# A change to a kernel

A Trainium2 kernel in raw Bass. Each change is traced through the code before it is run; then its result is given, and at the end why.

## The inputs

From the reference program:

~~~python
kernel_name = 'mk_conv_preact_d2_conv_nchw64_r2_44e20b'
~~~

The reference program's inputs, by name, type and shape:

~~~text
x: float32 [2, 32, 48, 48]
L0_conv_W1: float32 [16, 32]
L0_conv_b1: float32 [16]
L0_conv_a1: float32 [1]
L0_conv_W2: float32 [16, 32]
L0_conv_b2: float32 [16]
L0_conv_a2: float32 [1]
L0_conv_Wa: float32 [32, 32]
L0_conv_ba: float32 [32]
L0_conv_aa: float32 [1]
L0_conv_Wd: float32 [32, 32, 3, 3]
L0_conv_bd: float32 [32]
~~~

## The kernel

This version passes the check below. Parts that the changes do not touch are left out, as marked.

~~~python
from contextlib import ExitStack
import concourse.bass as bass
import concourse.mybir as mybir
import numpy as np
F32 = mybir.dt.float32
F32R = mybir.dt.float32r
ALU = mybir.AluOpType
ACT = mybir.ActivationFunctionType
AX = mybir.AxisListType
B, C, H, W = 2, 32, 48, 48
CR = C // 2
Q = H * W
HL, WL = H // 2, W // 2
L = HL * WL
HALF = L // 2
ROWS = 8
CHUNK = ROWS * W
NCH = Q // CHUNK
QUARTER = Q // 4
REFQ = L // 4
# ... lines 21 to 23 left out
TPC = 3
JW = W // TPC
NT = B * NCH * TPC
NG = B * NCH
LAG = 3
FILL = TPC * LAG
KP = WL + 1
PT = (HL + 2) * KP + 2
KROWS = 5
KB = 5
KEYS = [KROWS * KP] * 4 + [(HL - 4 * KROWS) * KP]
ZT = [1, 2, 3, 4, 5, 0]
P0, P1, P2, P3, P4, P5, PAIR0 = 0, 3, 6, 9, 12, 15, (18, 21)
DOWN0, UP5 = 24, 27
NTILES = 30
SLOT = [P0, P1, P2, P3, P4, P5]
# ... lines 40 to 53 stand in the diff
IM2COL = len(SHIFTS) + 3
# ... lines 55 to 82 stand in the diff
    return NSUMS * b + SUMS[name] + SUMS_EVERY[name] * jb + 1
# ... lines 84 to 95 stand in the diff
    with ExitStack() as ctx:
        def sb(name, shape, dt=F32):
            return ctx.enter_context(nc.sbuf_tensor(name, shape, dt))
        def pb(name, shape):
            return ctx.enter_context(nc.psum_tensor(name, shape, F32))
        def sem(name):
            return ctx.enter_context(nc.semaphore(name))
        def sems(name, n=B):
            return [sem(f"{name}{i}") for i in range(n)]
        ident = sb("ident", [128, 128])
# ... lines 106 to 115 stand in the diff
        comb1 = sb("comb1", [128, C])
# ... lines 117 to 124 stand in the diff
        bd6 = sb("bd6", [128, 1])
        bnst = sb("bnst", [128, 2, 6])
        bnst2 = sb("bnst2", [128, NCH, 6])
        mv2 = sb("mv2", [128, 4])
        mv = sb("mv", [128, 2])
        gm = [sb(f"gm{b}", [128, 4]) for b in range(B)]
        nt = sb("nt", [128, NTILES, PT])
        ys = sb("ys", [128, KB, CHUNK])
        ek = [sb(f"ek{b}", [128, KB, 128]) for b in range(B)]
# ... lines 134 to 138 left out
        mr = sb("mr", [128, 2, CHUNK], F32R)
        wh = [sb(f"wh{b}", [128, L], F32R) for b in range(B)]
        wl = [sb(f"wl{b}", [128, L], F32R) for b in range(B)]
        wr = [sb(f"wr{b}", [128, L], F32R) for b in range(B)]
        negm = sb("negm", [128, 2])
        psm = sb("psm", [128, 2])
        rps = sb("rps", [128, 2])
        wim = sb("wim", [128, L])
        wim8 = sb("wim8", [128, L])
        nrm = sb("nrm", [96, 12])
# ... lines 149 to 155 stand in the diff
            x2 = tmp("x2", [128, REFQ])
            slanted = tmp("slanted", [128, 2, HALF])
            mimg = tmp("mimg", [96, BLOCKS * CHUNK + 2])
            wimg = tmp("wimg", [96, L + 2 * (WL + 1)])
            sq = tmp("sq", [96, L + 2 * (WL + 1)])
            sv = tmp("sv", [96, L])
            emb = tmp("emb", [128, HL * KP])
        xd = sb("xd", [128, Q])
        zn = sb("zn", [W, C, H])
# ... lines 165 to 172 left out
        s_par = sem("params_in")
        s_wdin = sem("output_weights_in")
        s_cos = sem("cos_in")
        s_cosl = sem("cos_split")
        s_d1h = sem("cosine_w_high")
        s_x4 = sems("x_in")
        s_xin = sems("residual_x_in")
        s_mim = sems("match_im2col_in", NCH)
        s_wim = sems("ref_im2col_in")
        s_out = sem("stored")
# ... lines 183 to 195 stand in the diff
        s_x3 = sems("three_copies_in")
        s_xh = sems("three_copies_high")
        s_xl = sems("three_copies_split")
        s_sv = sems("squares_of_three_rows")
        s_sqp = sems("squares_pool")
        s_slant = sem("slanted")
        s_sign = sem("slope_signs")
        s_zero = sem("operands_zeroed")
        s_wd = sem("output_weights_signed")
        s_down0 = sems("row_after_shifted_in", TPC)
        s_up5 = sems("row_before_shifted_in", TPC)
        s_var = sems("variance")
        s_root = sems("inverse_root")
        s_x2 = sems("ref_x")
        s_xres = sems("x_plus_bias")
        s_mf = sem("misc_full")
        s_free = {"act": sem("misc_emptied_act"), "dve": sem("misc_emptied_dve")}
        s_mblk = sems("match_blocks")
        s_dup = sems("match_blocks_doubled")
        s_wimg = sems("ref_image")
        s_mimg = sems("match_image")
        s_sq = sems("squares")
# ... lines 218 to 220 left out
        s_w = sems("keys_ready")
        s_splith = sem("query_high")
        s_split = sem("query_split")
        s_sc = sem("scores")
        s_mx = sem("max")
        s_ex = sem("exp")
        s_rec = sem("inverse_sum")
        s_pn = sem("softmax")
        s_add = sem("row_sums")
        s_zt = sem("sums_turned")
        s_ys = sem("sums_copied")
        s_mb = sem("taps_block_done")
        s_fin = sem("x1_chunk")
        s_var2 = sems("variance2")
        s_root2 = sems("inverse_root2")
        s_x1out = sems("x1_stored")
        s_xr = sems("residual_in")
        s_nb = sem("negative_constants")
        s_xd = sems("x1_normalised")
        block = ctx.enter_context(nc.Block())
# ... lines 241 to 247 stand in the diff
            who, count = emptied(misc_no[name, b, i])
            eng.wait_ge(s_free[who], count)
        def group(eng, name, b, i):
            n = misc_no[name, b, i]
            eng.wait_ge(s_mf, n + 1)
            return bank(n)
        def strided(ap, start, *dims):
            return bass.AP(ap.tensor, ap.offset + start, [list(ap.ap[0])] + [list(d) for d in dims])
        def place_free(eng):
            eng.wait_ge(s_mf, misc_no["ek", B - 1, 1] + 1)
            for t in range(NCH):
                eng.wait_ge(s_mim[t], 16 * IM2COL * B)
            eng.wait_ge(s_wim[B - 1], 16 * IM2COL)
        def perform(jobs, handlers):
            for name, b, i in jobs:
                if name in handlers:
                    handlers[name](b, i)
# ... lines 265 to 271 left out
        def keys_at(tile, row, n, shift=0):
            at = (row + 1) * KP + 1 + shift
            return nt[:, tile, at:at + n]
        def chunk_rows(src, t, col=0, width=W):
            return strided(src, W * t + col, (W * NCH, ROWS), (1, width))
        def by_column_group(chunk):
            return strided(chunk, 0, (JW, ROWS), (JW * ROWS, TPC), (1, JW))
        def in_column_groups(src, t):
            return strided(src, CHUNK * t, (W, ROWS), (JW, TPC), (1, JW))
        def turned(bank, rows, col=0, width=W):
            return strided(bank[0:rows, :], 1 + col, (GP, ROWS), (1, width))
        @block.sync
# ... lines 284 to 291 stand in the diff
            def load_copies(b):
                if b:
                    sp.wait_ge(s_xl[b - 1], 2)
                for k in range(3):
                    sp.dma_start(x3f[C * k:C * (k + 1), :],
                                 x[b].rearrange("c h w -> c (h w)")).then_inc(s_x3[b], 16)
            def im2col(image, at, row, size, full, last, cols, done):
                pitch = image.shape[1]
                for k, (dx, n) in enumerate(SHIFTS):
# ... lines 301 to 303 left out
                    sp.dma_start(dst, src).then_inc(done, 16)
                if last is None:
                    return
                at = at + 2 * row + SHIFTS[2][0]
                src = image[64:64 + CR, at:at + size]
                for n in range(3):
                    sp.dma_start(last[CR * n:CR * (n + 1), cols], src).then_inc(done, 16)
            def ref_patches(b):
                sp.wait_ge(s_const, 6)
                sp.wait_ge(s_wimg[b], 1)
                if b:
                    sp.wait_ge(s_w[b - 1], 2)
                im2col(wimg, 1, WL, L, wim, wim8, slice(0, L), s_wim[b])
# ... lines 317 to 323 left out
            def output_weights():
                sp.wait_ge(s_wdin, 1)
# ... lines 326 to 333 left out
            def row_after(b):
                for jb in range(TPC):
                    sp.wait_ge(s_pn, TPC * NCH * b + jb + 1)
                    if b:
                        sp.wait_ge(s_add, sums_done(b - 1, "z5", jb))
                    sp.dma_start(nt[0:128 - JW, DOWN0 + jb, :], nt[JW:128, P0 + jb, :]).then_inc(s_down0[jb], 16)
            def row_before(b):
                for jb in range(TPC):
                    sp.wait_ge(s_pn, TPC * (NCH * (b + 1) - 1) + jb + 1)
                    if b:
# ... lines 344 to 361 stand in the diff
            for b in range(B):
                if b:
                    row_before(b)
                sp.wait_ge(s_fin, 4 * NCH * (b + 1))
                sp.dma_start(x1_copy[b], x1(b)).then_inc(s_x1out[b], 16)
                sp.wait_ge(s_x1out[b], 16)
                place_free(sp)
                pairs = x1_copy[b].rearrange("(p t) (h w) -> t h p w", t=2, w=W)
                for t in range(2):
                    dst = xr[b][H * t:H * (t + 1), :].rearrange("h (p w) -> h p w", w=W)
                    sp.dma_start(dst, pairs[t]).then_inc(s_xr[b], 16)
            for b in range(B):
                for i in range(2):
                    wait_emptied(sp, "d2", b, i)
# ... lines 376 to 379 left out
            sp.wait_ge(s_out, 16 * 4 * B)
        @block.gpsimd
        def _(pool):
            chain = [0]
            def link(ins):
                chain[0] += 1
                ins.then_inc(pool_chain, 1)
                pool.wait_ge(pool_chain, chain[0])
            link(pool.memset(ident[:, :], 0.0))
            pool.affine_select(out=ident[:, :], in_=ident[:, :], compare_op=ALU.not_equal, fill=1.0, base=0,
                               pattern=[[-1, 128]], channel_multiplier=1).then_inc(s_const, 1)
            pool.memset(ones[:, :], 1.0).then_inc(s_const, 1)
            link(pool.memset(mhalf[:, :], -0.5))
            pool.memset(mimg[:, 0:W + 1], 0.0).then_inc(s_const, 1)
# ... lines 394 to 399 stand in the diff
                pool.wait_ge(s_x4[b], 16 * 4)
                v = x4[b][:, :].rearrange("p (i u j v) -> p i u j v", u=2, j=WL, v=2)
                if b:
                    pool.wait_ge(s_mf, misc_no["conv2", b - 1, 1] + 1)
                link(pool.tensor_tensor(pairs2[:, :].rearrange("p (i u j) -> p i u j", u=2, j=WL), v[:, :, :, :, 0],
# ... lines 405 to 413 left out
            def mean(b, _):
                inverse_root(gm[b][:, :], mhalf[:, :], s_var[b], s_root[b])
            def squares(b, _):
# ... lines 417 to 454 left out
            def wrapped_sums(b, jb):
                for n in (2 * jb, 2 * jb + 1):
                    name, at = ("z5", "z0")[n // TPC], n % TPC
# ... lines 458 to 462 left out
            def row_sums(g, jb):
# ... lines 464 to 472 left out
                elif t == 3:
                    if b and jb == 0:
                        pool.wait_ge(s_zt, KB * (NCH * (b - 1) + 5))
                        pool.memset(nt[:, P1:P5, 0:KP], 0.0).then_inc(s_edge, 1)
# ... lines 477 to 483 left out
                    total(b, "z4", jb, P3 + jb, -1, P4 + jb, 0, P3 + jb, -1, HL)
            def deviation(b, i):
                rows = slice(64 + C * b, 64 + C * (b + 1))
                inverse_root(mv2[rows, :], mhalf[rows, :], s_var2[b], s_root2[b])
# ... lines 488 to 494 stand in the diff
                if s < NT:
                    row_sums(s // TPC, s % TPC)
# ... lines 497 to 513 stand in the diff
                if b == 0:
                    pe.wait_ge(s_comb, 1)
                o = misc("mean", b, 0)
                nc.tensor.matmul(o[:, 0:2], comb[:, :, :].rearrange("p q c -> p (q c)"), mv[:, :], start=True,
                                 stop=True).then_inc(s_mf, 1)
# ... lines 519 to 533 stand in the diff
                nc.tensor.matmul(o[:, 0:1], wsf[0:C, F_WA:F_WA + 4 * C], gm[b][0:C, 0:1], start=True,
                                 stop=True).then_inc(s_mf, 1)
            def conv2(b, i):
                if i == 0:
                    pe.wait_ge(s_wb2[b], 1)
# ... lines 539 to 560 stand in the diff
                o = misc("emb", b, i)
                v = x3[:, HALFQ * i:HALFQ * (i + 1)].rearrange("p (i u j v) -> p i u j v", u=2, j=WL, v=2)
                for n in range(4):
                    at = C * (3 - n)
                    last = nc.tensor.matmul(o[:, 0:HALF], wsta[:, at:at + 128], v[:, :, n // 2, :, n % 2],
                                            start=n == 0, stop=n == 3)
                last.then_inc(s_mf, 1)
            def embed_turned(b, i):
                wait_emptied(pe, "emb", b, 1)
                pe.wait_ge(s_wd, 1)
                o = misc("ek", b, i)
                for k, blk in enumerate(range(4) if i == 0 else range(4, 5)):
                    n, at = KEYS[blk], KROWS * KP * blk
                    last = nc.tensor.matmul(o[0:n, 128 * k:128 * (k + 1)], emb[:, at:at + n], wdf[:, :], start=True,
                                            stop=True)
                last.then_inc(s_mf, 1)
            def norm(b, _):
# ... lines 578 to 580 left out
                for n in range(6):
                    last = nc.tensor.matmul(o[0:96, n:n + 1], sv[:, 96 * n:96 * (n + 1)], ones[0:96, 0:1], start=True,
                                            stop=True)
                last.then_inc(s_mf, 1)
            def inverse_norms(b, i):
                pe.wait_ge(s_inv[b], 1)
                o = misc("inorm", b, i)
                for n in range(3):
                    last = nc.tensor.matmul(o[:, 96 * n:96 * (n + 1)],
# ... lines 590 to 592 left out
            def scores(t):
# ... lines 594 to 602 left out
                for n, (m, w) in enumerate(pairs):
                    for i in range(2):
                        last = nc.tensor.matmul(scores_of(t)[:, i, 0:HALF], m[:, k, cols], w[b][:, HALF * i:HALF * (i + 1)],
                                                start=n == 0, stop=n == 3)
                last.then_inc(s_sc, 1)
            def turn(k, blk):
# ... lines 609 to 615 left out
                else:
                    pe.wait_ge(s_ex, FILL)
                place, dr = ((P0, 0), (P1, -1), (P2, -1), (P3, -1), (P4, -1), (PAIR0[b], 0))[i]
                work = [(place + jb, JW * jb + dj, -dj) for jb in range(TPC) for dj in (0, -1, 1)]
                for at, (tile, col, shift) in enumerate(work):
                    last = nc.tensor.matmul(turned(zt[:, m % 2, :], n, col, JW), keys_at(tile, r + dr, n, shift),
                                            ident[:, :], start=at == 0, stop=at == len(work) - 1, is_transpose=True,
                                            skip_group_check=True)
                last.then_inc(s_zt, 1)
            def values(k, blk):
                b, n = k // NCH, KEYS[blk]
                pe.wait_ge(s_ys, KB * k + blk + 1)
# ... lines 628 to 633 stand in the diff
                                 stop=blk == KB - 1).then_inc(s_mb, 1)
            def x1_turned(b, i):
                part = slice(64 + C * b, 64 + C * (b + 1))
                pe.wait_ge(s_xd[b], i + 1)
                o = misc("zn", b, i)
                for k in range(16):
                    at = W * (16 * i + k)
                    last = nc.tensor.transpose(o[0:W, C * k:C * (k + 1)], xd[part, at:at + W], ident[part, part])
                last.then_inc(s_mf, 1)
            def cosine_w(b, i):
                pe.wait_ge(s_cos, 16)
                wait_emptied(pe, "zn", b, 2)
                o = misc("d1", b, i)
                for k in range(8):
                    c = 16 * i + 2 * k
                    last = nc.tensor.matmul(o[0:2 * H, W * k:W * (k + 1)], zn[:, c:c + 2, :].rearrange("w c h -> w (c h)"),
                                            cosm[0:W, 0:W], start=True, stop=True)
                last.then_inc(s_mf, 1)
            def cosine_h(b, i):
                pe.wait_ge(s_cosl, 1)
                wait_emptied(pe, "d1", b, i)
                o = misc("d2", b, i)
                cols = slice(CHUNK * i, CHUNK * (i + 1))
                for n, (lhs, rhs) in enumerate(((cosh, d1h), (cosh, d1l), (cosl, d1h))):
                    last = nc.tensor.matmul(o[0:2 * H, 0:CHUNK], lhs[:, :], rhs[:, cols], start=n == 0, stop=n == 2)
                last.then_inc(s_mf, 1)
            handlers = {"mean": mean, "bias_2": bias_2, "bias_1": bias_1, "bias_a": bias_a, "conv2": conv2, "conv1": conv1,
                        "emb": embed, "ek": embed_turned, "norm": norm,
                        "inorm": inverse_norms, "zn": x1_turned, "d1": cosine_w, "d2": cosine_h}
            perform(before, handlers)
            scores(0)
            for s in range(steps):
# ... lines 666 to 677 stand in the diff
                    values(k, 0)
                    turn(k, 2)
# ... lines 680 to 686 stand in the diff
                if k >= 0 and j == 2:
                    values(k, 3)
            values(NG - 1, 4)
            perform(behind, handlers)
        @block.scalar
        def _(act):
            def zeros():
                act.wait_ge(s_const, 2)
                def zero(dst, done):
                    shape = list(dst.shape)
                    one = strided(ones[0:shape[0], :], 0, *[(0, n) for n in shape[1:]])
                    nc.scalar.activation(dst, one, ACT.Copy, scale=0.0).then_inc(done, 1)
# ... lines 699 to 708 stand in the diff
                    act.wait_ge(s_mf, misc_no["emb", b - 1, 1] + 1)
                cols = slice(HALFQ * i, HALFQ * (i + 1))
                nc.scalar.activation(x3[:, cols], x3f[:, cols], ACT.Copy).then_inc(s_xh[b], 1)
            def ninth_taps(b, _):
                act.wait_ge(s_const, 6)
                act.wait_ge(s_mimg[b], 1)
                at = 1 + 2 * CHUNK + SHIFTS[2][0]
                for n in range(3):
                    nc.scalar.dma_start(v2[CR * n:CR * (n + 1), 0:CHUNK],
                                        mimg[64:64 + CR, at:at + CHUNK]).then_inc(s_mim[0], 16)
            def residual(b, _):
# ... lines 720 to 722 left out
                nc.scalar.activation(v2[part, :], v2[part, :], ACT.Identity, bias=bd6[part, 0:1]).then_inc(s_xres[b], 1)
            def slant(name, b, i, rows, which):
                o = group(act, name, b, i)
                k = convs.index((name, b, i))
                wait_emptied(act, ("bias_1", "bias_2", "bias_a")[which], b, 0)
# ... lines 728 to 734 stand in the diff
                k = g % 2
                act.wait_ge(s_mim[i], 16 * IM2COL * (b + 1))
                if g == 0:
                    act.wait_ge(s_zero, 3)
                if g >= 2:
                    act.wait_ge(s_sc, TPC * (g - 1))
# ... lines 741 to 744 left out
            def squares(b, _):
# ... lines 746 to 760 left out
            def exp(t):
# ... lines 762 to 767 left out
                nc.scalar.activation(strided(nt[:, tile_of(g, jb), :], KP + 1, (KP * HL // 2, 2), (KP, HL // 2), (1, WL)),
                                     strided(scores_of(t)[:, 0, :], 0, (512, 2), (WL, HL // 2), (1, WL)), ACT.Exp,
                                     bias=negm[:, t % 2:t % 2 + 1], accum_out=psm[:, t % 2:t % 2 + 1]).then_inc(s_ex, 1)
            def softmax(t):
                k = t % 2
                act.wait_ge(s_rec, t + 1)
                tile = nt[:, tile_of(t // TPC, t % TPC), KP + 1:KP + KP * HL]
                nc.scalar.activation(tile, tile, ACT.Copy, scale=rps[:, k:k + 1]).then_inc(s_pn, 1)
# ... lines 776 to 784 left out
            def cosine_w(b, i):
                if b and i == 0:
                    act.wait_ge(s_mf, misc_no["d2", b - 1, 1] + 1)
                o = group(act, "d1", b, i)
                nc.scalar.activation(d1h[:, CHUNK * i:CHUNK * (i + 1)], o[0:2 * H, 0:CHUNK], ACT.Copy).then_inc(s_d1h, 1)
            handlers = {"xh": x3_high, "ninth": ninth_taps, "residual": residual, "conv2": lambda b, i: slant("conv2", b, i, 96, 1),
# ... lines 791 to 794 left out
            for r in (2, 3):
                src = x[0].rearrange("c h w -> c (h w)")
                nc.scalar.dma_start(x4[0][C * r:C * (r + 1), :],
                                    src[:, QUARTER * r:QUARTER * (r + 1)]).then_inc(s_x4[0], 16)
            nc.scalar.dma_start(par[0:96, :], params[0:96, :]).then_inc(s_par, 16)
            nc.scalar.dma_start(par[96:128, 0:P_A1], params[0:C, 0:P_A1]).then_inc(s_par, 16)
            nc.scalar.dma_start(par[96:128, P_A1:NP], params[96:128, P_A1:NP]).then_inc(s_par, 16)
# ... lines 802 to 816 stand in the diff
            chain = [0]
            def link(ins):
                chain[0] += 1
                ins.then_inc(dve_chain, 1)
                dve.wait_ge(dve_chain, chain[0])
            def row_statistics(src, rows, stats, chunks):
                for i in chunks:
                    link(nc.vector.bn_stats(stats[rows, i, :], src[:, CHUNK * i:CHUNK * (i + 1)]))
            def variance(rows, stats, m, var_ready):
                link(nc.vector.bn_aggr(m[rows, 0:2], stats[rows, :, :]))
                nc.vector.tensor_scalar_add(m[rows, 1:2], m[rows, 1:2], GN_EPS).then_inc(var_ready, 1)
            def statistics(b, _):
                dve.wait_ge(s_x4[b], 16 * 4)
                for i in range(2):
                    link(nc.vector.bn_stats(bnst[:, i, :], x4[b][:, HALF * i:HALF * (i + 1)]))
                if b:
                    dve.wait_ge(s_mf, misc_no["mean", b - 1, 0] + 1)
# ... lines 834 to 836 left out
            def mean(b, _):
# ... lines 838 to 844 left out
            def x3_low(b, i):
                dve.wait_ge(s_xh[b], i + 1)
                part, cols = slice(C, 2 * C), slice(HALFQ * i, HALFQ * (i + 1))
                nc.vector.tensor_tensor(x3[part, cols], x3f[part, cols], F(x3[part, cols]),
                                        ALU.subtract).then_inc(s_xl[b], 1)
            def constants():
# ... lines 851 to 853 left out
                nc.vector.tensor_scalar_mul(comb[:, :, :], strided(comb1[:, :], 0, (0, 4), (1, C)), 0.25).then_inc(s_comb, 1)
# ... lines 855 to 857 left out
            def slope_signs():
                dve.wait_ge(s_par, 48)
                link(nc.vector.tensor_scalar(sign[:, :], par[:, P_A1:P_A1 + 3], 1.0, -2.0, ALU.is_gt, ALU.mult))
                nc.vector.tensor_scalar_add(sign[:, :], sign[:, :], 1.0).then_inc(s_sign, 1)
                dve.wait_ge(s_sign, 1)
                link(nc.vector.scalar_tensor_tensor(out=kscale[:, :], in0=sign[:, 0:1], scalar=SOFTMAX_SCALE,
                                                    in1=sign[:, 1:2], op0=ALU.mult, op1=ALU.mult))
                link(nc.vector.tensor_scalar(smask[:, 1, :], mask[:, :], sign[:, 1:2], 0.25, ALU.mult, ALU.mult))
                nc.vector.tensor_scalar_mul(smask[:, 0, :], mask[:, :], sign[:, 0:1]).then_inc(s_smask, 1)
            def weights(b, _):
# ... lines 868 to 884 stand in the diff
                dve.wait_ge(s_root[b], 1)
                root = gm[b][0:96, 3:4]
                nc.vector.tensor_scalar(wsf[:, F_WA:NF].rearrange("p (n c) -> p n c", c=C),
# ... lines 888 to 912 stand in the diff
                nc.vector.memset(strided(image[64:96, :], 1, (row, rows)), 0.0).then_inc(ready, 1)
            def prelu(name, b, i, rows, which, dst):
                k = convs.index((name, b, i))
                o = group(dve, name, b, i)
# ... lines 917 to 923 stand in the diff
                if b and i == 0:
                    dve.wait_ge(s_wim[b - 1], 16 * IM2COL)
                    dve.wait_ge(s_sq[b - 1], 2)
                    dve.wait_ge(s_sqp[b - 1], 1)
                at = WL + 1 + HALF * i
                prelu("conv2", b, i, 96, 1, wimg[:, at:at + HALF].rearrange("p (h w) -> p h w", w=WL))
                if i == 1:
                    wait_emptied(dve, "conv2", b, 1)
                    edges(wimg[:, WL:], WL, HL, s_wimg[b])
            def match_image(b, i):
# ... lines 934 to 938 left out
                at = CHUNK + 1 + W * i
                prelu("conv1", b, i, 96, 0, strided(mimg[:, :], at, (CHUNK, NCH), (1, W)))
                if i == ROWS - 1:
                    wait_emptied(dve, "conv1", b, i)
                    n, last = CHUNK - W, CHUNK * (BLOCKS - 1)
# ... lines 944 to 953 left out
            def embed_keys(b, i):
                o = group(dve, "ek", b, i)
                n, first, blocks = (KEYS[0], 0, 4) if i == 0 else (KEYS[4], 4, 1)
# ... lines 957 to 982 left out
            def inverse_sum(t):
                k = t % 2
                dve.wait_ge(s_ex, t + 1)
                nc.vector.reciprocal(rps[:, k:k + 1], psm[:, k:k + 1]).then_inc(s_rec, 1)
# ... lines 987 to 993 left out
            def finish(k, n):
# ... lines 995 to 1000 left out
                rows = ROWS - 1 if si and t == NCH - 1 else ROWS
# ... lines 1002 to 1013 left out
            def x1_normalise(b, i):
# ... lines 1015 to 1020 left out
                rows, cols = x1_rows(b), slice(Q // 3 * i, Q // 3 * (i + 1))
                nc.vector.tensor_scalar(xd[rows, cols], x1(b)[:, cols], mv2[rows, 0:1], mv2[rows, 3:4], ALU.subtract,
                                        ALU.mult).then_inc(s_xd[b], 1)
            def cosine_w_low(b, i):
# ... lines 1025 to 1027 left out
                nc.vector.tensor_tensor(d1l[:, cols], o[0:2 * H, 0:CHUNK], F(d1h[:, cols]),
                                        ALU.subtract).then_inc(s_free["dve"], 1)
            def cosine_split(b, _):
                if b == 0:
                    dve.wait_ge(s_cos, 16)
                    link(nc.vector.tensor_copy(cosh[:, :], cosm[:, :]))
                    nc.vector.tensor_tensor(cosl[:, :], cosm[:, :], F(cosh[:, :]), ALU.subtract).then_inc(s_cosl, 1)
# ... lines 1035 to 1041 left out
            handlers = {"xs": statistics, "mean": mean, "xl": x3_low, "weights": weights, "wst": stacked_weights,
                        "bias_2": lambda b, i: biases("bias_2", b, 96, 1),
                        "bias_1": lambda b, i: biases("bias_1", b, 96, 0),
                        "bias_a": lambda b, i: biases("bias_a", b, 128, 2),
                        "conv2": ref_image, "conv1": match_image, "emb": embed, "ek": embed_keys, "norm": norms,
# ... lines 1047 to 1075 stand in the diff
                        finish(k - 1, 1)
                if k >= 0 and j == 2:
# ... lines 1078 to 1084 stand in the diff
def kernel(**inputs):
    import concourse.bacc as bacc
    from concourse.bass_utils import run_bass_kernel_spmd
    a = {k.replace("L0_conv_", ""): np.asarray(v) for k, v in inputs.items()}
    par = np.zeros((128, NP), np.float32)
    w1t, w2t, wat = a["W1"].T, a["W2"].T, a["Wa"].T
    wdt = a["Wd"].transpose(1, 2, 3, 0).reshape(C, 9 * C)
    for r in range(3):
        rows = slice(32 * r, 32 * (r + 1))
# ... lines 1094 to 1100 left out
        par[rows, P_BA] = a["ba"]
# ... lines 1102 to 1108 left out
    ins = [nc.dram_tensor(n, v.shape, F32, kind="ExternalInput").ap() for n, v in arrays.items()]
# ... lines 1110 to 1113 left out
~~~

## The check

Each version is built for the chip and then run in the instruction-level simulator with its race detector on. The run must end, and the outputs must be finite and agree with the reference within bounds. A version can fail by a data race, a semaphore race, a deadlock, NaN or inf, wrong values, a read of memory that it has not written, or a refusal by the build. The simulator fills memory that was never written with NaN and refuses most reads of bytes that still belong to an earlier tile.

## Change 1, to the kernel above

~~~diff
--- before.py
+++ after.py
@@ -40,14 +40,14 @@
 SUMS = {"pair0": 0, "z1": 3, "pair2": 6, "z2": 7, "z3": 12, "pair4": 15, "z4": 16, "z5": 21, "z0": 24}
 SUMS_EVERY = {"pair0": 1, "z1": 1, "pair2": 2, "z2": 2, "z3": 1, "pair4": 2, "z4": 2, "z5": 1, "z0": 1}
 NSUMS = 27
-NTILE_EDGES = 4
+NTILE_EDGES = 3
 NPOOL_EDGES = NTILE_EDGES
 SUMS_FOR = [6, 12, 15, 21, 24, 27]
 GP = W + 2
 P_W1, P_W2, P_WA, P_WD = 0, 96, 192, 288
 P_B1, P_B2, P_BA, P_A1, P_A2, P_AA, P_BD = 576, 577, 578, 579, 580, 581, 582
 NP = 584
-F_W1, F_WA, NF = 0, 96, 96 + 4 * C
+F_WA, NF = 0, 4 * C
 HALFQ = Q // 2
 BLOCKS = NCH + 2
 SHIFTS = [(0, 3), (-1, 3), (1, 2)]
@@ -55,28 +55,37 @@
 EMPTIES = {"mean": "dve", "bias_2": "dve", "bias_1": "dve", "bias_a": "dve", "conv2": "dve", "conv1": "dve", "emb": "dve", "ek": "dve", "norm": "dve", "inorm": "dve", "zn": "act", "d1": "dve",
            "d2": "dve"}
 BEFORE = [
-    ("xs", (0,)), ("mean", (0,)), ("weights", (0,)), ("bias_2", (0,)), ("conv2", (0, 1)), ("bias_1", (0,)),
-    ("conv1", (0, 1)), ("squares", (0,)), ("conv1", (2, 3, 4, 5, 6, 7)), ("norm", (0,)),
-    ("inorm", (0, 1)), ("ninth", (0,)), ("xh", (0, 1)), ("keys", (0, 1)), ("split", (0, 1))]
+    ("xs", 0, (0,)), ("mean", 0, (0,)), ("weights", 0, (0,)), ("bias_2", 0, (0,)), ("conv2", 0, (0, 1)),
+    ("squares", 0, (0,)), ("bias_1", 0, (0,)), ("conv1", 0, (0, 1)), ("xs", 1, (0,)), ("conv1", 0, (2, 3, 4)),
+    ("mean", 1, (0,)), ("conv1", 0, (5,)), ("norm", 0, (0,)), ("conv1", 0, (6, 7)), ("inorm", 0, (0, 1)),
+    ("ninth", 0, (0,)), ("keys", 0, (0, 1)), ("split", 0, (0, 1))]
 SPREAD = [
-    ("wst", 0, 1, 1, 1), ("xl", 0, 2, 1, 1), ("bias_a", 0, 1, 3, 1), ("emb", 0, 2, 6, 3), ("ek", 0, 2, 12, 2),
-    ("xs", 1, 1, 16, 1), ("mean", 1, 1, 19, 1), ("xh", 1, 2, 20, 1), ("xl", 1, 2, 22, 1), ("weights", 1, 1, 22, 1),
-    ("bias_2", 1, 1, 24, 1), ("wst", 1, 1, 25, 1), ("bias_1", 1, 1, 26, 1), ("conv2", 1, 2, 26, 1), ("bias_a", 1, 1, 28, 1),
-    ("residual", 0, 1, 28, 1), ("conv1", 1, 8, 30, 1), ("squares", 1, 1, 30, 1), ("norm", 1, 1, 35, 1),
-    ("inorm", 1, 2, 39, 1), ("keys", 1, 2, 42, 1), ("emb", 1, 2, 47, 2), ("ek", 1, 2, 52, 2), ("residual", 1, 1, 60, 1),
+    ("weights", 1, 1, 0, 1), ("bias_2", 1, 1, 1, 1), ("wst", 0, 1, 2, 1), ("conv2", 1, 2, 3, 1), ("bias_1", 1, 1, 5, 1),
+    ("conv1", 1, 8, 6, 1.5), ("squares", 1, 1, 8, 1), ("xh", 0, 2, 9, 3), ("xl", 0, 2, 11, 3), ("bias_a", 0, 1, 11, 1),
+    ("norm", 1, 1, 14, 1), ("emb", 0, 2, 17, 2), ("inorm", 1, 2, 20, 2), ("ek", 0, 2, 23, 2), ("keys", 1, 2, 24, 2),
+    ("xh", 1, 2, 30, 2), ("wst", 1, 1, 31, 1), ("xl", 1, 2, 33, 2), ("bias_a", 1, 1, 34, 1), ("residual", 0, 1, 36, 1),
+    ("emb", 1, 2, 39, 2), ("ek", 1, 2, 45, 2), ("residual", 1, 1, 60, 1),
     ("stats", 0, 6, 91, 1), ("deviation", 0, 1, 98, 1), ("x1n", 0, 3, 102, 2), ("zn", 0, 3, 108, 1),
     ("d1", 0, 2, 115, 2), ("d2", 0, 2, 121, 2)]
 SPLIT_LEAD = 10
+BEHIND_PE = {
+    "act": {"conv2": 1, "conv1": 1, "emb": 1, "zn": 1, "d1": 1},
+    "dve": {"mean": 2, "bias_2": 2, "bias_1": 2, "bias_a": 2, "conv2": 2, "conv1": 2, "emb": 2, "ek": 2, "norm": 2,
+            "inorm": 2, "keys": 1, "d1": 2, "d2": 2},
+    "pool": {"mean": 3, "norm": 3, "squares": 1, "split": 1, "deviation": 1}}
 def stages(b, *names):
     return [(name, b, i) for name, n in names for i in range(n)]
 def side_jobs():
-    before = [(name, 0, k) for name, parts in BEFORE for k in parts]
+    before = [(name, b, k) for name, b, parts in BEFORE for k in parts]
+    starts = [(first + int(k * pace), name, b, k) for name, b, n, first, pace in SPREAD for k in range(n)]
+    starts += [(3 * TPC * g - SPLIT_LEAD, "split", g // NCH, g % NCH) for g in range(2, NG)]
+    starts.sort(key=lambda job: job[0])
     gaps = {}
-    for name, b, n, first, pace in SPREAD:
-        for k in range(n):
-            gaps.setdefault(divmod(first + int(k * pace), 3), []).append((name, b, k))
-    for g in range(2, NG):
-        gaps.setdefault(divmod(3 * TPC * g - SPLIT_LEAD, 3), []).append(("split", g // NCH, g % NCH))
+    for eng in ("pe", "act", "dve", "pool"):
+        gaps[eng] = {}
+        for at, name, b, k in starts:
+            at += BEHIND_PE.get(eng, {}).get(name, 0)
+            gaps[eng].setdefault(divmod(at, 3), []).append((name, b, k))
     behind = stages(1, ("stats", 6), ("deviation", 1), ("x1n", 3), ("zn", 3), ("d1", 2), ("d2", 2))
     return before, gaps, behind
 def sums_done(b, name, jb):
@@ -84,12 +93,13 @@
 def program(nc, x, params, dct, x1_copy, out):
     before, gaps, behind = side_jobs()
     steps = TPC * (NG + LAG)
-    ordered = before + [job for s in range(steps) for n in range(3) for job in gaps.get((s, n), [])] + behind
-    assert max(gaps)[0] < steps
+    ordered = before + [job for s in range(steps) for n in range(3) for job in gaps["pe"].get((s, n), [])] + behind
+    assert all(max(g)[0] < steps for g in gaps.values())
     plan = [job for job in ordered if job[0] in EMPTIES]
     misc_no = {job: n for n, job in enumerate(plan)}
     convs = [job for job in plan if job[0] in ("conv2", "conv1", "emb")]
-    nbefore = sum(name in EMPTIES for name, _, _ in before)
+    nfour = sum(name in EMPTIES for name, _, _ in before)
+    nfour += sum(name in EMPTIES for (s, _), jobs in gaps["pe"].items() if s < FILL for name, _, _ in jobs)
     def emptied(n):
         eng = EMPTIES[plan[n][0]]
         return eng, sum(EMPTIES[name] == eng for name, _, _ in plan[:n + 1])
@@ -106,10 +116,9 @@
         ones = sb("ones", [128, 128])
         par = sb("par", [128, NP])
         wsf = sb("wsf", [96, NF])
-        wst1 = sb("wst1", [96, 96], F32R)
         wsta = sb("wsta", [96, 7 * C], F32R)
-        wb1 = sb("wb1", [128, 4, 96])
-        wb2 = sb("wb2", [128, 4, 96])
+        wb1 = [sb(f"wb1{b}", [128, 4, 96]) for b in range(B)]
+        wb2 = [sb(f"wb2{b}", [128, 4, 96]) for b in range(B)]
         mask = sb("mask", [128, 4])
         smask = sb("smask", [128, 2, 4])
         comb = sb("comb", [128, 4, C])
@@ -117,8 +126,8 @@
         cosm = sb("cosm", [2 * W, 2 * W])
         cosh = sb("cosh", [2 * W, 2 * W], F32R)
         cosl = sb("cosl", [2 * W, 2 * W], F32R)
-        bias = sb("bias", [128, 3])
-        sbias = sb("sbias", [128, 3])
+        bias = sb("bias", [128, B, 3])
+        sbias = sb("sbias", [128, B, 3])
         sign = sb("sign", [128, 3])
         kscale = sb("kscale", [128, 1])
         mhalf = sb("mhalf", [128, 1])
@@ -149,7 +158,7 @@
         with ExitStack() as over:
             def tmp(name, shape, dt=F32):
                 return over.enter_context(nc.sbuf_tensor(name, shape, dt))
-            x4 = [tmp("x4", [128, QUARTER])] * B
+            x4 = [tmp(f"x4{b}", [128, QUARTER]) for b in range(B)]
             x3f = tmp("x3f", [96, Q])
             x3 = tmp("x3", [96, Q], F32R)
             pairs2 = tmp("pairs2", [128, QUARTER // 2])
@@ -183,13 +192,14 @@
         s_const = sem("constants")
         s_tiles = sem("tile_edges_zeroed")
         s_edge = sem("row_before_zeroed")
+        s_blank = sem("shifted_tiles_zeroed")
         s_bd6 = sem("output_bias")
         dve_chain = sem("dve_chain")
         pool_chain = sem("pool_chain")
         s_comb = sem("quarters_to_channels")
         s_stat = sems("quarter_statistics")
         s_wb2 = sems("ref_weights_scaled")
-        s_wb1 = sem("match_weights_scaled")
+        s_wb1 = sems("match_weights_scaled")
         s_wsf = sems("stacked_weights_scaled")
         s_wst = sems("stacked_weights_split")
         s_smask = sem("signed_masks")
@@ -241,7 +251,7 @@
         def F(ap):
             return ap.bitcast(F32)
         def bank(n):
-            if n < nbefore:
+            if n < nfour:
                 return (pm[:, 0, :], pm[:, 1, :], yt[:, 0, :], yt[:, 1, :])[n % 4]
             return pm[:, n % 2, :]
         def wait_emptied(eng, name, b, i):
@@ -284,8 +294,6 @@
         def _(sp):
             def load_x(b, quarters):
                 src = x[b].rearrange("c h w -> c (h w)")
-                if b:
-                    sp.wait_ge(s_mf, misc_no["conv1", b - 1, ROWS - 1] + 1)
                 for r in quarters:
                     sp.dma_start(x4[b][C * r:C * (r + 1), :],
                                  src[:, QUARTER * r:QUARTER * (r + 1)]).then_inc(s_x4[b], 16)
@@ -344,18 +352,19 @@
                         sp.wait_ge(s_add, sums_done(b - 1, "z0", jb))
                     sp.dma_start(nt[JW:128, UP5 + jb, :], nt[0:128 - JW, P5 + jb, :]).then_inc(s_up5[jb], 16)
             load_x(0, range(2))
+            load_x(1, range(4))
             output_weights()
             load_copies(0)
             for b in range(B):
                 sp.dma_start(x1(b), x[b].rearrange("c h w -> c (h w)")).then_inc(s_xin[b], 16)
             sp.dma_start(cosm[:, :], dct).then_inc(s_cos, 16)
             ref_patches(0)
-            load_x(1, range(4))
             match_patches(0)
             sp.wait_ge(s_tiles, NTILE_EDGES)
+            sp.wait_ge(s_blank, 1)
             row_after(0)
+            ref_patches(1)
             load_copies(1)
-            ref_patches(1)
             match_patches(1)
             row_before(0)
             row_after(1)
@@ -394,6 +403,9 @@
             pool.memset(mimg[:, BLOCKS * CHUNK + 1 - W:], 0.0).then_inc(s_const, 1)
             pool.memset(wimg[:, 0:WL + 1], 0.0).then_inc(s_const, 1)
             pool.memset(wimg[:, WL + 1 + L:], 0.0).then_inc(s_const, 1)
+            def shifted_tiles():
+                pool.memset(nt[:, DOWN0:NTILES, KP:PT - KP - 2], 0.0).then_inc(s_blank, 1)
+                pool.wait_ge(s_blank, 1)
             def zeros():
                 pool.memset(wdf[:, :], 0.0).then_inc(s_wdin, 1)
             def pooled(b, _):
@@ -488,7 +500,10 @@
             handlers = {"xs": pooled, "mean": mean, "squares": squares, "norm": inverse_norms, "split": query_low,
                         "deviation": deviation}
             zeros()
-            perform(before, handlers)
+            first = before.index(("weights", 0, 0))
+            perform(before[:first], handlers)
+            shifted_tiles()
+            perform(before[first:], handlers)
             output_weights()
             pool.wait_ge(s_wd, 1)
             for s in range(steps):
@@ -497,17 +512,17 @@
                 if s >= TPC * NCH and s // TPC % NCH == 0:
                     wrapped_sums(s // TPC // NCH - 1, s % TPC)
                 for n in range(3):
-                    perform(gaps.get((s, n), []), handlers)
+                    perform(gaps["pool"].get((s, n), []), handlers)
             perform(behind, handlers)
         @block.tensor
         def _(pe):
             def misc(name, b, i):
                 n = misc_no[name, b, i]
-                if n < nbefore:
+                if n < nfour:
                     if n >= 4:
                         wait_emptied(pe, *plan[n - 4])
                 else:
-                    wait_emptied(pe, *plan[max(n - 2, nbefore - 1)])
+                    wait_emptied(pe, *plan[max(n - 2, nfour - 1)])
                 return bank(n)
             def mean(b, _):
                 pe.wait_ge(s_stat[b], 1)
@@ -519,15 +534,11 @@
             def bias_2(b, _):
                 pe.wait_ge(s_wb2[b], 1)
                 o = misc("bias_2", b, 0)
-                nc.tensor.matmul(o[0:96, 0:1], wb2[:, 0, :], gm[b][:, 2:3], start=True, stop=True).then_inc(s_mf, 1)
+                nc.tensor.matmul(o[0:96, 0:1], wb2[b][:, 0, :], gm[b][:, 2:3], start=True, stop=True).then_inc(s_mf, 1)
             def bias_1(b, _):
-                if b == 0:
-                    pe.wait_ge(s_wb1, 1)
-                else:
-                    pe.wait_ge(s_wsf[b], 2)
+                pe.wait_ge(s_wb1[b], 1)
                 o = misc("bias_1", b, 0)
-                w = wb1[0:C, 0, :] if b == 0 else wsf[0:C, F_W1:F_W1 + 96]
-                nc.tensor.matmul(o[0:96, 0:1], w, gm[b][0:C, 0:1], start=True, stop=True).then_inc(s_mf, 1)
+                nc.tensor.matmul(o[0:96, 0:1], wb1[b][0:C, 0, :], gm[b][0:C, 0:1], start=True, stop=True).then_inc(s_mf, 1)
             def bias_a(b, _):
                 pe.wait_ge(s_wsf[b], 1)
                 o = misc("bias_a", b, 0)
@@ -539,22 +550,15 @@
                     pe.wait_ge(s_x2[b], 1)
                 o = misc("conv2", b, i)
                 for k in range(2):
-                    last = nc.tensor.matmul(o[0:96, REFQ * k:REFQ * (k + 1)], wb2[:, 2 * i + k, :], x2[:, :],
+                    last = nc.tensor.matmul(o[0:96, REFQ * k:REFQ * (k + 1)], wb2[b][:, 2 * i + k, :], x2[:, :],
                                             start=True, stop=True)
                 last.then_inc(s_mf, 1)
             def conv1(b, i):
+                pe.wait_ge(s_wb1[b], 1)
+                pe.wait_ge(s_x4[b], 16 * 4)
                 o = misc("conv1", b, i)
-                if b == 0:
-                    pe.wait_ge(s_wb1, 1)
-                    pe.wait_ge(s_x4[b], 16 * 4)
-                    last = nc.tensor.matmul(o[0:96, 0:HALF], wb1[:, i // 2, :],
-                                            x4[b][:, HALF * (i % 2):HALF * (i % 2 + 1)], start=True, stop=True)
-                else:
-                    pe.wait_ge(s_wst[b], 2)
-                    pe.wait_ge(s_xl[b], i // 4 + 1)
-                    last = nc.tensor.matmul(o[0:96, 0:HALF], wst1[:, :], x3[:, HALF * i:HALF * (i + 1)], start=True,
-                                            stop=True)
-                last.then_inc(s_mf, 1)
+                nc.tensor.matmul(o[0:96, 0:HALF], wb1[b][:, i // 2, :], x4[b][:, HALF * (i % 2):HALF * (i % 2 + 1)],
+                                 start=True, stop=True).then_inc(s_mf, 1)
             def embed(b, i):
                 pe.wait_ge(s_wst[b], 1)
                 pe.wait_ge(s_xl[b], i + 1)
@@ -628,6 +632,8 @@
                 if blk == 0:
                     if k % NCH == 0:
                         wait_emptied(pe, "ek", b, 1)
+                    if k == 0:
+                        wait_emptied(pe, *plan[nfour - 1])
                     if k >= 2:
                         pe.wait_ge(s_fin, 4 * (k - 1))
                 nc.tensor.matmul(yt[:, k % 2, 0:CHUNK], ek[b][0:n, blk, :], ys[0:n, blk, :], start=blk == 0,
@@ -666,12 +672,12 @@
                 k, j = s // TPC - LAG, s % TPC
                 if s + 1 < NT:
                     scores(s + 1)
-                perform(gaps.get((s, 0), []), handlers)
+                perform(gaps["pe"].get((s, 0), []), handlers)
                 if k >= 0 and j == 0:
                     turn(k, 0)
                     if k:
                         values(k - 1, 4)
-                perform(gaps.get((s, 1), []), handlers)
+                perform(gaps["pe"].get((s, 1), []), handlers)
                 if k >= 0 and j == 0:
                     turn(k, 1)
                 if k >= 0 and j == 1:
@@ -680,7 +686,7 @@
                 if k >= 0 and j == 2:
                     values(k, 2)
                     turn(k, 4)
-                perform(gaps.get((s, 2), []), handlers)
+                perform(gaps["pe"].get((s, 2), []), handlers)
                 if k >= 0 and j == 1:
                     values(k, 1)
                     turn(k, 3)
@@ -699,10 +705,9 @@
                 zero(nt[:, :, 0:KP], s_tiles)
                 zero(nt[:, :, PT - KP - 2:], s_tiles)
                 zero(strided(nt[:, 0, :], KP, (PT, NTILES - 2 * TPC), (KP, HL)), s_tiles)
-                zero(nt[:, DOWN0:NTILES, KP:PT - KP - 2], s_tiles)
-                zero(mr[:, :, :], s_zero)
                 for b in range(B):
                     zero(wr[b][:, :], s_zero)
+                zero(mr[:, :, :], s_zero)
             def x3_high(b, i):
                 act.wait_ge(s_x3[b], 48)
                 if b:
@@ -728,7 +733,7 @@
                 if k >= 2:
                     wait_emptied(act, *convs[k - 2])
                 nc.scalar.activation(slanted[0:rows, k % 2, :], o[0:rows, 0:HALF], ACT.Identity,
-                                     bias=sbias[0:rows, which:which + 1],
+                                     bias=sbias[0:rows, b, which:which + 1],
                                      scale=par[0:rows, P_A1 + which:P_A1 + which + 1]).then_inc(s_slant, 1)
             def query_high(b, i):
                 g = NCH * b + i
@@ -802,15 +807,16 @@
             zeros()
             perform(before, handlers)
             exp(0)
-            softmax(0)
             for s in range(steps):
+                if s < FILL:
+                    softmax(s)
                 if s + 1 < NT:
                     exp(s + 1)
-                perform(gaps.get((s, 0), []), handlers)
-                perform(gaps.get((s, 1), []), handlers)
-                if s + 1 < NT:
+                perform(gaps["act"].get((s, 0), []), handlers)
+                perform(gaps["act"].get((s, 1), []), handlers)
+                if FILL <= s + 1 < NT:
                     softmax(s + 1)
-                perform(gaps.get((s, 2), []), handlers)
+                perform(gaps["act"].get((s, 2), []), handlers)
             perform(behind, handlers)
         @block.vector
         def _(dve):
@@ -868,17 +874,12 @@
                 if b == 0:
                     slope_signs()
                     dve.wait_ge(s_smask, 1)
-                else:
-                    dve.wait_ge(s_mf, misc_no["conv2", b - 1, 1] + 1)
                 dve.wait_ge(s_root[b], 1)
                 root = gm[b][:, 3:4]
-                nc.vector.scalar_tensor_tensor(out=wb2[:, :, :], in0=strided(par[:, :], P_W2, (0, 4), (1, 96)), scalar=root,
-                                               in1=strided(smask[:, :, :], 4, (1, 4), (0, 96)), op0=ALU.mult,
-                                               op1=ALU.mult).then_inc(s_wb2[b], 1)
-                if b == 0:
-                    nc.vector.scalar_tensor_tensor(out=wb1[:, :, :], in0=strided(par[:, :], P_W1, (0, 4), (1, 96)),
-                                                   scalar=root, in1=strided(smask[:, :, :], 0, (1, 4), (0, 96)),
-                                                   op0=ALU.mult, op1=ALU.mult).then_inc(s_wb1, 1)
+                for wb, at, which, done in ((wb2, P_W2, 1, s_wb2), (wb1, P_W1, 0, s_wb1)):
+                    nc.vector.scalar_tensor_tensor(out=wb[b][:, :, :], in0=strided(par[:, :], at, (0, 4), (1, 96)), scalar=root,
+                                                   in1=strided(smask[:, :, :], 4 * which, (1, 4), (0, 96)), op0=ALU.mult,
+                                                   op1=ALU.mult).then_inc(done[b], 1)
             def stacked_weights(b, _):
                 if b:
                     dve.wait_ge(s_mf, misc_no["emb", b - 1, 1] + 1)
@@ -888,25 +889,17 @@
                                         strided(par[0:96, :], P_WA, (0, 4), (1, C)), root, sign[0:96, 2:3], ALU.mult,
                                         ALU.mult).then_inc(s_wsf[b], 1)
                 dve.wait_ge(s_wsf[b], 1)
-                if b:
-                    nc.vector.tensor_scalar(wsf[:, F_W1:F_WA], par[0:96, P_W1:P_W1 + 96], root, sign[0:96, 0:1], ALU.mult,
-                                            ALU.mult).then_inc(s_wsf[b], 1)
-                    dve.wait_ge(s_wsf[b], 2)
                 mid = slice(3 * C, 4 * C)
                 link(nc.vector.tensor_copy(wsta[:, mid], wsf[:, F_WA:F_WA + C]))
                 nc.vector.tensor_tensor(wsta[64:96, mid], wsf[64:96, F_WA:F_WA + C], F(wsta[64:96, mid]),
                                         ALU.subtract).then_inc(s_wst[b], 1)
                 dve.wait_ge(s_wst[b], 1)
-                if b:
-                    link(nc.vector.tensor_copy(wst1[:, :], wsf[:, F_W1:F_WA]))
-                    nc.vector.tensor_tensor(wst1[64:96, :], wsf[64:96, F_W1:F_WA], F(wst1[64:96, :]),
-                                            ALU.subtract).then_inc(s_wst[b], 1)
             def biases(name, b, rows, col):
                 o = group(dve, name, b, 0)
-                link(nc.vector.scalar_tensor_tensor(out=bias[0:rows, col:col + 1], in0=par[0:rows, P_B1 + col:P_B1 + col + 1],
+                link(nc.vector.scalar_tensor_tensor(out=bias[0:rows, b, col:col + 1], in0=par[0:rows, P_B1 + col:P_B1 + col + 1],
                                                     scalar=sign[0:rows, col:col + 1], in1=o[0:rows, 0:1], op0=ALU.mult,
                                                     op1=ALU.subtract))
-                nc.vector.tensor_tensor(sbias[0:rows, col:col + 1], bias[0:rows, col:col + 1],
+                nc.vector.tensor_tensor(sbias[0:rows, b, col:col + 1], bias[0:rows, b, col:col + 1],
                                         par[0:rows, P_A1 + col:P_A1 + col + 1], ALU.mult).then_inc(s_free["dve"], 1)
             def edges(image, row, rows, ready):
                 link(nc.vector.memset(strided(image[32:64, :], row, (row, rows)), 0.0))
@@ -917,7 +910,7 @@
                 dve.wait_ge(s_slant, k + 1)
                 w = list(dst.shape)[-1]
                 nc.vector.scalar_tensor_tensor(out=dst, in0=o[0:rows, 0:HALF].rearrange("p (h w) -> p h w", w=w),
-                                               scalar=bias[0:rows, which:which + 1],
+                                               scalar=bias[0:rows, b, which:which + 1],
                                                in1=slanted[0:rows, k % 2, :].rearrange("p (h w) -> p h w", w=w),
                                                op0=ALU.add, op1=ALU.max).then_inc(s_free["dve"], 1)
             def ref_image(b, i):
@@ -1047,29 +1040,31 @@
                         "inorm": keys_scaled, "keys": keys_low, "stats": x1_statistics, "deviation": x1_deviation,
                         "x1n": x1_normalise, "residual": cosine_split, "d1": cosine_w_low, "d2": result}
             constants()
-            perform(before[:before.index(("squares", 0, 0))], handlers)
+            perform(before, handlers)
             nc.vector.tensor_scalar_mul(bd6[64:128, :], par[64:128, P_BD:P_BD + 1], 1.0 / 6.0).then_inc(s_bd6, 1)
-            perform(before[before.index(("squares", 0, 0)):], handlers)
             maximum(0)
-            inverse_sum(0)
             for s in range(steps):
                 k, j = s // TPC - LAG, s % TPC
                 if k >= 0 and j == 1:
                     sums_copied(k, 1)
                 if k >= 0 and j == 2:
                     sums_copied(k, 3)
+                if s + 1 == FILL:
+                    inverse_sum(s)
                 if s + 1 < NT:
                     maximum(s + 1)
-                perform(gaps.get((s, 0), []), handlers)
+                if s + 1 < FILL:
+                    inverse_sum(s)
+                perform(gaps["dve"].get((s, 0), []), handlers)
                 if k >= 1 and j == 1:
                     finish(k - 1, 0)
                 if k >= 1 and j == 2:
                     finish(k - 1, 2)
-                if s + 1 < NT:
+                if FILL <= s + 1 < NT:
                     inverse_sum(s + 1)
                 if k >= 0 and j == 0:
                     sums_copied(k, 0)
-                perform(gaps.get((s, 1), []), handlers)
+                perform(gaps["dve"].get((s, 1), []), handlers)
                 if k >= 0 and j == 1:
                     sums_copied(k, 2)
                     if k:
@@ -1078,7 +1073,7 @@
                     if k:
                         finish(k - 1, 3)
                     sums_copied(k, 4)
-                perform(gaps.get((s, 2), []), handlers)
+                perform(gaps["dve"].get((s, 2), []), handlers)
             for n in range(4):
                 finish(NG - 1, n)
             perform(behind, handlers)
~~~

### Trace

1. The hunks, in the diff's order:
   - Constants: `NTILE_EDGES` goes from 4 to 3, and `F_W1` goes away.
   - `BEFORE` gains a b field. `SPREAD` is repacked, and `BEHIND_PE` gives each engine its own gap table.
   - `nbefore` becomes `nfour`, which extends the four-bank rotation (`pm`, `yt`) to all gaps with s < 9.
   - Buffers: `wst1` goes; `wb1`, `wb2`, `x4`, `bias` and `sbias` become one per b. `s_blank` is new and `s_wb1` is doubled.
   - SP: `load_x(1)` is early and unguarded, `s_blank` is waited for, and `ref_patches(1)` precedes `load_copies(1)`.
   - Pool: `shifted_tiles` runs between two parts of `before`.
   - PE: `conv1` and `bias_1` use `wb1[b]`; `values(0,0)` waits for `plan[nfour - 1]`.
   - ACT: one `nt` zeroing leaves, the `s_zero` order changes, and `softmax(s)` moves for s < 9.
   - DVE: `weights` is rewritten, the early `inverse_sum` moves, and `bd6` comes later.

2. Counts of zeroing. ACT keeps three `zero(..., s_tiles)` calls, so SP's `sp.wait_ge(s_tiles, NTILE_EDGES)` with 3 is met. `s_zero` still gets 2 + 1 = 3.
   - Pool now writes `nt[:, DOWN0:NTILES, KP:PT-KP-2]`. ACT writes columns 0:KP and PT-KP-2: of all tiles, and the left columns of tiles 0 to 23 only. The bytes are disjoint.
   - The DMAs of `row_after` and `row_before` overwrite partitions of tiles 24 to 29. SP waits for both `s_tiles` ≥ 3 and `s_blank` ≥ 1 first. Pool itself waits for `s_blank`.

3. PE slots from `SPREAD`: weights1 0, bias_2 1, wst0 2, conv2 3 and 4, bias_1 5, conv1 6, 7, 9, 10, 12, 13, 15, 16, bias_a0 11, norm1 14, emb0 17 and 19, inorm1 20 and 22, ek0 23 and 25, bias_a1 34, emb1 39 and 41, ek1 45 and 47.
   - Does the cumulative count in `emptied(n)` still name the right job? Every DVE-emptied name has the same offset, 2, and `zn` alone is emptied by ACT. The stable sort keeps PE order on DVE. conv2, conv1 and emb all have offset 1 on ACT, so `convs.index` agrees with the order of `s_slant`. The counts hold.

4. Banks. For n < nfour, PE waits for `plan[n - 4]`, the last user of the same bank. For n = nfour and nfour + 1 it waits for `plan[nfour - 1]`; for nfour + 2 it waits for nfour. Only `pm[n % 2]` is used from there.
   - `values(0,0)` at s = 10 is the first accumulation into `yt` after the extended rotation. It waits for `plan[nfour - 1]`, which is `ek` 0,1. All earlier plan entries are emptied by DVE, so that cumulative count covers every `yt` reader.

5. Can that wait close a cycle? `ek` 0,1 is PE slot 25, hence DVE slot 27 = (9,0). DVE reaches (9,0) before `sums_copied(0,0)`, which needs PE's `turn(0,0)` at s = 9. PE has no bank-taking job at slots 26 to 33, so nothing in those slots waits for DVE to empty a bank before that turn. At s = 10 DVE's `sums_copied(0,1)` needs `turn(0,1)` from s = 9. No cycle.

6. Softmax order in the fill.
   - DVE at s = 0: `maximum(1)`, `inverse_sum(0)`. ACT at s = 0: `softmax(0)`, `exp(1)`. `inverse_sum(0)` needs `exp(0)`, issued before the loop; `maximum(1)` needs `scores(1)`, first on PE at s = 0.
   - At s = 4: `maximum(5)`, `inverse_sum(4)`; `exp(4)` was issued at s = 3.
   - At s = 8: `inverse_sum(8)`, `maximum(9)`, then `inverse_sum(9)`; ACT does `softmax(8)`, `exp(9)`, `softmax(9)`. From s = 9 the old order holds. At s = 46, t = 47 is the last. Each t occurs once.
   - Is `negm[:, (s+1)%2]` overwritten while `exp(s-1)` reads it, now that `maximum` goes first? `inverse_sum(s-1)` ran a step before with `s_ex` ≥ s, which is the completion of `exp(s-1)`. Closed.
   - `psm` parity: `exp(s+1)` follows `softmax(s)`, which waits for `s_rec` ≥ s+1, beyond the read by `inverse_sum(s-1)`. `rps` is rewritten after `exp(t)`, which ACT issues after `softmax(t-2)`. That last point rests on ACT, which the Trainium skill's PSUM page calls a strict FIFO queue, and the relation is unchanged.

7. Slot dependencies of batch 1.
   - weights1 at DVE slot 0 waits for `s_root[1]`, from Pool's `mean` 1 in `before`. Pool's order there is xs0, mean0, blank, squares0, xs1, mean1, norm0, split0. DVE's xs1 comes before PE's mean1, so `s_stat[1]` arrives.
   - conv2 on ACT at slot 4 needs bias_2 emptied, DVE slot 3. conv1 on ACT at slot 7 needs bias_1 emptied, DVE slot 7; DVE's earlier slots need ACT only to slot 5, so this closes.
   - conv2 on DVE at slot 5 waits for `s_wim[0]`, `s_sq[0]` and `s_sqp[0]`, all fed by work in `before` and by SP's `ref_patches(0)`.
   - norm1 on Pool is slot 17; PE's inorm1 at slot 20 waits for `s_inv[1]`. xl0 on DVE is 11 and 14, emb0 on PE 17 and 19. wst0 is slot 2, before bias_a0 at 11; bias_a0 is emptied at 13, before emb0 on ACT at 18.
   - wst1 at 31 waits for emb0's `s_mf`, hence for `bias_a0`'s read of `wsf` as well. xh1 on ACT at 30 needs `load_copies(1)`, which waits for `s_xl[0]` = 2 at DVE slot 14.
   - Split g = 2 is at slot 8 on ACT and waits for `s_sc` ≥ 3, set by `scores(2)` at PE step 1.

8. SP order. `ref_patches(1)` waits for `s_wimg[1]` (DVE slot 6) and `s_w[0]` = 2 (in `before`). It stands behind `row_after(0)`, which needs `s_pn` 1 to 3, from ACT steps 0 to 2. Nothing there depends on a later SP item. The body of `match_patches` and the first waits of `match_image` are left out.

9. New buffers. Is `x4[1]` safe without the removed wait? It is its own tensor, loaded by four DMAs, and `statistics`, `pooled` and `conv1` wait for 64. `wb1[1]` and `wb2[1]` have no earlier reader, so dropping the conv2 wait is sound; PE waits for `s_wb1[b]`, `s_wb2[b]`.
   - The `smask` offset `4 * which` gives row 1 for W2 and row 0 for W1, as before. `bias[0:rows, b, col:col+1]` is a [rows, 1] scalar, and the slant reads the same b.
   - `conv1` with `wb1` for b = 1 repeats the method already used for b = 0, with K = 128 and 288 columns.
   - The second `x4` moves the overlay under `xd` and `zn`. `place_free` waits for the last `ek`, `s_mim` and `s_wim`, beyond every reader of the shifted buffers. That `x1_normalise` waits likewise stands in left-out lines.
   - Growth is 2,304 bytes for `x4` and 3,072 for the weights, less 768; the total cannot be formed.

10. Late jobs. `bd6` is written at the end of `before`; `residual` is at slot 36. deviation0 on Pool is 99, before x1n at 102. zn, d1 and d2 keep their order with offsets 1 and 2. `max(g)[0]` is below 57 for each engine.

11. Forecast. No fault survives. The riskiest new access is the first `yt` accumulation after the extended rotation, closed by `wait_emptied(pe, *plan[nfour - 1])`. Residual risk lies in the left-out waits around `mimg` reuse, the overlay and space. A pass is expected.

Verdict before the run: it passes the check (chance of passing: 81 in 100).

### Result

The version passed the check.

## Why change 1 passed

A near version failed with a data race:

~~~text
RaceCondition: Serialization hazard (Pool instruction with Q7 core 2 writing SBUF partitions 32-47 then Pool instruction with Q7 core 0 writing SBUF partitions 32-47): the earlier instruction is Pool instruction #18 and engine Pool is only synchronized with Pool instructions through #17 when the current instruction issues; two Q7 cores both reading, or both writing, the same 16 SBUF partitions at the same time can corrupt data and hang the Pool engine (seen on trn2 hardware). Make the Pool engine wait for the earlier instruction's completion before it issues the current one.
Earlier instruction:
[cut]
~~~

From that version to this one:

~~~diff
--- before.py
+++ after.py
@@ -41,5 +41,5 @@
 SUMS_EVERY = {"pair0": 1, "z1": 1, "pair2": 2, "z2": 2, "z3": 1, "pair4": 2, "z4": 2, "z5": 1, "z0": 1}
 NSUMS = 27
-NTILE_EDGES = 4
+NTILE_EDGES = 3
 NPOOL_EDGES = NTILE_EDGES
 SUMS_FOR = [6, 12, 15, 21, 24, 27]
@@ -193,4 +193,5 @@
         s_tiles = sem("tile_edges_zeroed")
         s_edge = sem("row_before_zeroed")
+        s_blank = sem("shifted_tiles_zeroed")
         s_bd6 = sem("output_bias")
         dve_chain = sem("dve_chain")
@@ -361,4 +362,5 @@
             match_patches(0)
             sp.wait_ge(s_tiles, NTILE_EDGES)
+            sp.wait_ge(s_blank, 1)
             row_after(0)
             ref_patches(1)
@@ -403,5 +405,6 @@
             pool.memset(wimg[:, WL + 1 + L:], 0.0).then_inc(s_const, 1)
             def shifted_tiles():
-                pool.memset(nt[:, DOWN0:NTILES, KP:PT - KP - 2], 0.0).then_inc(s_tiles, 1)
+                pool.memset(nt[:, DOWN0:NTILES, KP:PT - KP - 2], 0.0).then_inc(s_blank, 1)
+                pool.wait_ge(s_blank, 1)
             def zeros():
                 pool.memset(wdf[:, :], 0.0).then_inc(s_wdin, 1)
~~~

The place most easily broken is Pool's new memset in `shifted_tiles`, `pool.memset(nt[:, DOWN0:NTILES, KP:PT - KP - 2], 0.0)`. It starts at partition 0, so core 2 writes partitions 32-47. A following Pool instruction that starts at partition 32 gives those partitions to core 0.

The rule comes from the message: two Q7 cores both writing, or both reading, the same 16 partitions can corrupt data and hang the engine, so Pool must wait for the earlier completion. The GPSIMD page adds that consecutive Pool instructions are no barrier between cores.

The near version incremented `s_tiles` and Pool went on at once. Its message has Pool synchronized only through #17 when #18 is the earlier instruction. Instruction #18 is likely this memset. The later one is likely in `squares`, the next job on Pool, whose body is left out.

Here `pool.wait_ge(s_blank, 1)` directly after the memset holds Pool until it completes. `s_blank` has this one increment, whereas `s_tiles` also counts ACT's zeroing. With the increment moved, `NTILE_EDGES = 3` matches ACT's three, and SP's `sp.wait_ge(s_blank, 1)` keeps `row_after(0)` behind the zeroing.

On a chip. No chip run of this version is shown, and a pass in the simulator leaves that open.

The trace in hindsight. The forecast was right, but the trace did not reach the risk that the near version shows: step 2 notes "Pool itself waits for `s_blank`" without saying what that wait guards, and step 11 ranks the `yt` rotation first. Steps 3 to 5 close that rotation soundly.

Step 6 is false in "At s = 46, t = 47 is the last": `NCH` is 2304 / 384 = 6, `NT` is 36, so t = 35 at s = 34 is the last. Step 10's limit in "below 57" is wrong: `steps` is 3 * (12 + 3) = 45, and the largest key is 41, from `d2` at 123 + 2. Step 9's growth leaves out `bias` and `sbias`, which each gain 12 bytes per partition.

Steps 8 and 9 rested partly on left-out lines. The result settles space, and those waits for the simulator only.

To carry over. When a full-height Pool memset is inserted among Pool instructions that may start at another partition, check that Pool is synchronized with its completion before such an instruction issues, as here by a wait on a semaphore that no other engine increments.
